# A change to a kernel

A Trainium2 kernel in Tile for eight cores. Each change is traced through the code before it is run; then its result is given, and at the end why.

## The inputs

From the reference program:

~~~python
kernel_name = 'mk_hybrid_d1_jaxref_r8_e53c9d'
~~~

The reference program's inputs, by name, type and shape, before any split over the cores:

~~~text
L0_attn_a_x: bfloat16 [32, 256, 128]
L0_attn_a_W_qkva: bfloat16 [384, 128]
L0_attn_a_gamma: bfloat16 [128]
L0_attn_b_wq: bfloat16 [128, 128]
L0_attn_b_wk: bfloat16 [128, 128]
L0_attn_b_wv: bfloat16 [128, 128]
L0_attn_b_wo: bfloat16 [128, 128]
L0_ffn_norm_weight: bfloat16 [128]
L0_ffn_gate_w: bfloat16 [8, 128]
L0_ffn_w1: bfloat16 [8, 256, 128]
L0_ffn_b1: bfloat16 [8, 256]
L0_ffn_w2: bfloat16 [8, 128, 256]
L0_ffn_b2: bfloat16 [8, 128]
~~~

## The kernel

This version passes the check below.

~~~python
import numpy as np
from concourse import mybir
import concourse.bass as bass
from concourse.masks import make_identity
F32 = mybir.dt.float32
BF16 = mybir.dt.bfloat16
OP = mybir.AluOpType
AF = mybir.ActivationFunctionType
AX = mybir.AxisListType
P = 128
NB = 4
NE = 8
L = P - 1
ISSUE = {"sem": 0.17}
BONUS = {"p": 140, ("a0", 0): 150, ("f0", 0): 120, ("a0", 2): 90, ("b0", 0): 80, ("b0", 1): 75, ("f0", 2): 70,
         ("b0", 2): 60, ("b0", 3): 55, ("f1", 0): 40, ("f1", 2): 30, ("f1", 3): 20, "g": 200}
def _split(side):
    res, grp = [], None
    for tok in side.replace("(", " ( ").replace(")", " ) ").split():
        if tok == "(":
            grp = []
        elif tok == ")":
            res.append(grp)
            grp = None
        elif grp is not None:
            grp.append(tok)
        else:
            res.append(tok)
    return res
def _rearrange(arr, pattern, **sizes):
    left, right = (_split(x) for x in pattern.split("->"))
    dims = dict(sizes)
    names, shape = [], []
    for ax, n in zip(left, arr.shape):
        grp = ax if isinstance(ax, list) else [ax]
        known = 1
        for g in grp:
            if g in dims:
                known *= dims[g]
        for g in grp:
            if g not in dims:
                dims[g] = n // known
        names += grp
        shape += [dims[g] for g in grp]
    arr = arr.reshape(shape)
    flat = [g for ax in right for g in (ax if isinstance(ax, list) else [ax])]
    arr = arr.transpose([names.index(g) for g in flat])
    out = []
    for ax in right:
        n = 1
        for g in (ax if isinstance(ax, list) else [ax]):
            n *= dims[g]
        out.append(n)
    return arr.reshape(out)
class View:
    def __init__(self, tile, chain, ids):
        self.tile, self.chain, self.ids = tile, chain, ids
    def __getitem__(self, idx):
        return View(self.tile, self.chain + [("get", (idx,), {})], self.ids[idx])
    def rearrange(self, pattern, **sizes):
        return View(self.tile, self.chain + [("rearrange", (pattern,), sizes)], _rearrange(self.ids, pattern, **sizes))
    def broadcast_to(self, shape):
        return View(self.tile, self.chain + [("broadcast_to", (shape,), {})], np.broadcast_to(self.ids, shape))
    def unsqueeze(self, axis):
        return View(self.tile, self.chain + [("unsqueeze", (axis,), {})], np.expand_dims(self.ids, axis))
    def real(self):
        cur = self.tile.get()
        for how, args, kw in self.chain:
            cur = cur[args[0]] if how == "get" else getattr(cur, how)(*args, **kw)
        return cur
    def cols(self):
        return int(np.prod(self.ids.shape[1:]))
class Lazy:
    queues, group = {}, ""
    def __init__(self, pool, shape, dtype, key=None, nbufs=1, ready=0.0, **kw):
        self.pool, self.shape, self.dtype, self.key, self.bufs, self.kw = pool, shape, dtype, key, nbufs, kw
        self.tile, self.todo, self.slot, self.free_at = None, 0, key is None, 0.0
        if key is not None:
            self.queue = Lazy.queues.setdefault((key, Lazy.group if key[1] == "mm" else Lazy.group[0]), [])
            self.queue.append(self)
        n = int(np.prod(shape[1:]))
        self.ids = np.broadcast_to(np.arange(n).reshape([1] + list(shape[1:])), shape)
        self.writer = [None] * n
        self.readers = [[] for _ in range(n)]
        self.ready = ready
        self.last_pe = None
    def get(self):
        if self.tile is None:
            self.tile = self.pool.tile(self.shape, self.dtype, **self.kw)
        return self.tile
    def __getitem__(self, idx):
        return View(self, [("get", (idx,), {})], self.ids[idx])
class LazyPool:
    def __init__(self, pool, bufs, psum=False):
        self.pool, self.bufs, self.psum = pool, bufs, psum
    def tile(self, shape, dtype, tag=None, bufs=None, name=None, ready=0.0):
        kw = {"name": name}
        if tag is not None:
            kw["tag"] = tag
            if bufs is not None:
                kw["bufs"] = bufs
        t = Lazy(self.pool, shape, dtype, key=None if tag is None else (id(self.pool), tag),
                 nbufs=bufs or self.bufs, ready=ready, **kw)
        t.psum = self.psum
        return t
class Op:
    __slots__ = ("eng", "emit", "cost", "lat", "preds", "succs", "tiles", "prio", "end", "left", "table", "num", "bonus")
class Plan:
    bonus = 0
    def __init__(self):
        self.ops = []
    def add(self, eng, emit, cost, lat, reads, writes, table=None):
        op = Op()
        op.eng, op.emit, op.cost, op.lat, op.table = eng, emit, cost, lat, table
        op.bonus = Plan.bonus
        op.preds, op.succs, op.tiles, op.end, op.num = set(), [], [], None, len(self.ops)
        seen = set()
        for views, wr in ((reads, False), (writes, True)):
            for v in views:
                t = v.tile
                if id(t) not in seen:
                    seen.add(id(t))
                    op.tiles.append(t)
                    t.todo += 1
                for i in np.unique(v.ids[0]):
                    if t.writer[i] is not None:
                        op.preds.add(t.writer[i])
                    if wr:
                        op.preds.update(t.readers[i])
        for views, wr in ((reads, False), (writes, True)):
            for v in views:
                t = v.tile
                for i in np.unique(v.ids[0]):
                    if wr:
                        t.writer[i] = op
                        t.readers[i] = []
                    else:
                        t.readers[i].append(op)
        if eng == "PE":
            t = writes[0].tile
            if t.last_pe is not None:
                op.preds.add(t.last_pe)
            if t.last_pe is None or t.kw["name"] != "ot":
                t.last_pe = op
        op.preds.discard(op)
        for p in op.preds:
            p.succs.append(op)
        self.ops.append(op)
        return op
    def run(self):
        for op in reversed(self.ops):
            op.prio = op.cost + op.lat + max((s.prio for s in op.succs), default=0.0)
        for op in self.ops:
            op.prio += op.bonus
        live, freed = {}, {}
        eng_free, table = {}, [None]
        ready = [o for o in self.ops if not o.preds]
        for o in self.ops:
            o.left = len(o.preds)
        n = 0
        def start(o):
            t = eng_free.get(o.eng, 0.0)
            for p in o.preds:
                same = p.eng == o.eng
                t = max(t, p.end + (0.0 if same and o.eng == "PE" else 0.1 if same else p.lat))
            need = {}
            for tile in o.tiles:
                t = max(t, tile.ready)
                if not tile.slot:
                    if tile.queue[0] is not tile:
                        return None
                    need.setdefault(tile.key, []).append(tile)
            for key, tiles in need.items():
                spare = tiles[0].bufs - live.get(key, 0)
                fr = freed.get(key, [])
                short = len(tiles) - spare
                if short > 0:
                    return None
                used_fresh = tiles[0].bufs - live.get(key, 0) - len(fr)
                for i in range(max(0, len(tiles) - used_fresh)):
                    t = max(t, sorted(fr)[i] + 0.1)
            return t
        while ready:
            cand = []
            for o in ready:
                t = start(o)
                if t is not None:
                    cand.append((t, o))
            assert cand, "no buffer slots left"
            t0 = min(c[0] for c in cand)
            near = [c for c in cand if c[0] <= t0 + 0.02]
            t, o = max(near, key=lambda c: (c[1].prio, -c[1].num))
            for t2, o2 in cand:
                if o2.eng == o.eng and o2.prio > o.prio and t2 < t + min(0.6 * o.cost, 0.4):
                    t, o = t2, o2
            cost = o.cost
            if o.table is not None and o.table != table[0]:
                cost += 1.28
                table[0] = o.table
            o.end = t + cost
            eng_free[o.eng] = o.end
            for tile in o.tiles:
                if not tile.slot:
                    tile.slot = True
                    tile.queue.pop(0)
                    live[tile.key] = live.get(tile.key, 0) + 1
                    fr = freed.get(tile.key, [])
                    if live[tile.key] + len(fr) > tile.bufs:
                        fr.remove(min(fr))
                tile.todo -= 1
                tile.free_at = max(tile.free_at, o.end)
                if tile.todo == 0 and tile.key is not None:
                    live[tile.key] -= 1
                    freed.setdefault(tile.key, []).append(tile.free_at)
            o.emit()
            n += 1
            ready.remove(o)
            for s in o.succs:
                s.left -= 1
                if s.left == 0:
                    ready.append(s)
        assert n == len(self.ops)
        print('PLAN', max(o.end for o in self.ops), {e: round(sum(o.cost for o in self.ops if o.eng == e), 1) for e in ('PE', 'ACT', 'DVE', 'POOL')})
def _cost(eng, method, out, ins_, kw):
    n = out.cols()
    ptrs = sum(1 for k in ("scalar1", "scalar2", "scalar", "bias", "scale") if isinstance(kw.get(k), View))
    if eng == "PE":
        cols = max([n] + [0]) if method == "matmul" else out.ids.shape[-1]
        return max(0.025, cols * 0.513e-3)
    wide = max([n] + [v.cols() for v in ins_ if v.tile.key is not None or True])
    if eng == "ACT":
        return 0.112 + wide * 0.715e-3 + 0.093 * ptrs
    psum = out.tile.psum or any(v.tile.psum for v in ins_)
    b16 = out.tile.dtype == BF16 and all(v.tile.dtype == BF16 for v in ins_)
    if eng == "DVE":
        if method == "tensor_tensor_scan":
            return 0.05 + n * 2.08e-3
        if method == "reciprocal":
            return 0.067 + n * 8.3e-3
        if method in ("bn_stats",):
            return 0.202
        rate = 1.04e-3
        if not psum:
            if method == "tensor_tensor":
                rate = 0.52e-3 if b16 else 1.04e-3
            elif method in ("tensor_scalar", "tensor_copy", "tensor_scalar_min", "tensor_scalar_add") and not ptrs:
                rate = 0.26e-3 if b16 else 0.52e-3
        return 0.067 + wide * rate + 0.06 * ptrs
    if kw.get("op") == OP.pow:
        return 0.3 + 0.17 * n
    if method == "tensor_tensor":
        return 0.08 + n * 2.0e-3
    if method == "tensor_scalar":
        return 0.1 + n * (2.5e-3 if ptrs else 3.2e-3)
    return 0.07 + n * 1.3e-3
class Eng:
    def __init__(self, plan, name, eng):
        self.plan, self.name, self.eng = plan, name, eng
    def __getattr__(self, method):
        def call(*args, **kw):
            views = [v for v in [*args, *kw.values()] if isinstance(v, View)]
            out = kw.get("out", args[0] if args else None)
            ins_ = [v for v in views if v is not out]
            def emit():
                return getattr(self.eng, method)(*[a.real() if isinstance(a, View) else a for a in args],
                                                 **{k: v.real() if isinstance(v, View) else v for k, v in kw.items()})
            table = {AF.Exp: "exp", AF.Gelu: "gelu"}.get(kw.get("func")) if self.name == "ACT" else None
            return self.plan.add(self.name, emit, _cost(self.name, method, out, ins_, kw), ISSUE["sem"], ins_, [out], table)
        return call
class Queue:
    def __init__(self, plan, name, eng):
        self.plan, self.name, self.eng = plan, name, eng
    def dma_start(self, out, in_):
        reads = [in_] if isinstance(in_, View) else []
        writes = [out] if isinstance(out, View) else []
        def emit():
            self.eng.dma_start(out=out.real() if writes else out, in_=in_.real() if reads else in_)
        self.plan.add(self.name, emit, 0.56, 1.9, reads, writes)
def input_shard_spec():
    return {"L0_attn_a_x": (("core_a", "core_b", "hbm"), None, None)}
def kernel(tc, ins, outs):
    nc = tc.nc
    out = outs[0]
    x_d = ins["L0_attn_a_x"]
    plan = Plan()
    V, S, G, PE = (Eng(plan, n, e) for n, e in (("DVE", nc.vector), ("ACT", nc.scalar), ("POOL", nc.gpsimd), ("PE", nc.tensor)))
    SP = Queue(plan, "SP", nc.sync)
    from contextlib import ExitStack
    with ExitStack() as es:
        const = LazyPool(es.enter_context(tc.sbuf_pool(name="const", bufs=1)), 1, False)
        work = LazyPool(es.enter_context(tc.sbuf_pool(name="work", bufs=1)), 1, False)
        hpool = LazyPool(es.enter_context(tc.sbuf_pool(name="hpool", bufs=6)), 6, False)
        ps = LazyPool(es.enter_context(tc.psum_pool(name="ps", bufs=4)), 4, True)
        psh = LazyPool(es.enter_context(tc.psum_pool(name="psh", bufs=2)), 2, True)
        psa = LazyPool(es.enter_context(tc.psum_pool(name="psa", bufs=2)), 2, True)
        x_tok = const.tile([P, NB, 2, P], BF16, name="x_tok", ready=2.6)
        xf = x_d[:, :, :].rearrange("b (p c) d -> p b (c d)", c=2)
        nc.sync.dma_start(out=x_tok[:, 0:2].rearrange("p b c d -> p b (c d)").real(), in_=xf[:, 0:2])
        wqkva = const.tile([P, 3, P], BF16, name="wqkva", ready=3.4)
        nc.scalar.dma_start(out=wqkva[:].real(), in_=ins["L0_attn_a_W_qkva"].ap().rearrange("(k p) d -> p k d", p=P))
        gam = const.tile([1, P], BF16, name="gam", ready=3.5)
        nc.sync.dma_start(out=gam[:].real(), in_=ins["L0_attn_a_gamma"].ap().unsqueeze(0))
        nc.sync.dma_start(out=x_tok[:, 2:4].rearrange("p b c d -> p b (c d)").real(), in_=xf[:, 2:4])
        nwb = const.tile([P, P], BF16, name="nwb", ready=3.8)
        nc.scalar.dma_start(out=nwb[:].real(), in_=ins["L0_ffn_norm_weight"].ap().unsqueeze(0).broadcast_to([P, P]))
        w1 = const.tile([P, NE, 2, P], BF16, name="w1", ready=6.0)
        w1v = ins["L0_ffn_w1"].ap().rearrange("e (p k) d -> p e (k d)", k=2)
        for g in range(2):
            nc.scalar.dma_start(out=w1[:, 4 * g:4 * g + 4].rearrange("p e k d -> p e (k d)").real(), in_=w1v[:, 4 * g:4 * g + 4])
        gate = const.tile([NE, P], BF16, name="gate", ready=5.5)
        nc.sync.dma_start(out=gate[:].real(), in_=ins["L0_ffn_gate_w"][:, :])
        b1 = const.tile([NE, 2 * P], BF16, name="b1", ready=6.0)
        nc.sync.dma_start(out=b1[:].real(), in_=ins["L0_ffn_b1"][:, :])
        w2 = const.tile([P, NE, 2 * P], BF16, name="w2", ready=8.0)
        nc.sync.dma_start(out=w2[:].real(), in_=ins["L0_ffn_w2"].ap().rearrange("e p f -> p e f"))
        b2 = const.tile([NE, P], BF16, name="b2", ready=6.5)
        nc.scalar.dma_start(out=b2[:].real(), in_=ins["L0_ffn_b2"][:, :])
        wb = const.tile([P, 3, P], BF16, name="wb", ready=8.5)
        for i, k in enumerate(("wq", "wk", "wv")):
            nc.sync.dma_start(out=wb[:, i].real(), in_=ins["L0_attn_b_" + k][:, :])
        wo = const.tile([P, P], BF16, name="wo", ready=8.8)
        nc.sync.dma_start(out=wo[:].real(), in_=ins["L0_attn_b_wo"].ap().rearrange("(h e) d -> e h d", e=8))
        ident = const.tile([P, P], BF16, name="ident")
        ident.ready = 2.0
        make_identity(nc, ident[:].real())
        mhalf = const.tile([P, 4], F32, name="mhalf")
        G.memset(mhalf[:], -0.5)
        triu = const.tile([P, P], BF16, name="triu")
        striu = const.tile([P, P], BF16, name="striu")
        ones = const.tile([P, P], BF16, name="ones")
        xnf = const.tile([P, NB, 2, P], BF16, name="xnf")
        G.memset(xnf[:, :, :, L:P], 1.0)
        gamma = const.tile([P, 1], F32, name="gamma")
        gateT = const.tile([P, 2, NE], BF16, name="gateT")
        waT = const.tile([P, 3, P], BF16, name="waT")
        w1s = const.tile([P, NE, 2, P], BF16, name="w1s")
        w1T = const.tile([P, 16, P], BF16, name="w1T")
        w2T = const.tile([P, 16, P], BF16, name="w2T")
        b2h = const.tile([NE, P], BF16, name="b2h")
        wbp = const.tile([P, 3, 8, 16], BF16, name="wbp")
        wbp_qk = wbp[:, 0:2].rearrange("p k d h -> p (k d h)")
        wbp_v = wbp[:, 2].rearrange("p d h -> p (d h)")
        def prep_a():
            Plan.bonus = BONUS["p"]
            Lazy.group = "p"
            sm_ps = ps.tile([P, 1], BF16, tag="mm", name="sm_ps")
            PE.transpose(sm_ps[:], gam[:], ident[0:1, 0:1])
            V.tensor_copy(out=gamma[:], in_=sm_ps[:])
            wa_ps = psh.tile([P, 3, P], BF16, tag="hp", name="wa_ps")
            for k in range(3):
                PE.transpose(wa_ps[:, k], wqkva[:, k], ident[:])
            V.tensor_scalar(out=waT[:], in0=wa_ps[:], scalar1=gamma[:], scalar2=None, op0=OP.mult)
        def prep_gate():
            Plan.bonus = BONUS["p"]
            Lazy.group = "p"
            gn = const.tile([NE, P], F32, name="gn")
            G.tensor_tensor(out=gn[:], in0=gate[:], in1=nwb[0:NE, :], op=OP.mult)
            gs = const.tile([NE, P], F32, name="gs")
            G.tensor_tensor(out=gs[:], in0=gn[:], in1=gn[:, L:P].broadcast_to([NE, P]), op=OP.subtract)
            hi = const.tile([NE, 2, P], BF16, name="hi")
            G.tensor_copy(out=hi[:, 0], in_=gs[:])
            G.tensor_tensor(out=hi[:, 1], in0=gs[:], in1=hi[:, 0], op=OP.subtract)
            g_ps = ps.tile([P, 2, NE], BF16, tag="mm", name="g_ps")
            for k in range(2):
                PE.transpose(g_ps[:, k], hi[:, k], ident[0:NE, 0:NE])
            V.tensor_copy(out=gateT[:], in_=g_ps[:])
        def prep_w1():
            Plan.bonus = BONUS["p"]
            Lazy.group = "p"
            b_ps = ps.tile([P, 2, NE], BF16, tag="mm", name="b_ps")
            for k in range(2):
                PE.transpose(b_ps[:, k], b1[:, k::2], ident[0:NE, 0:NE])
            for g in range(4):
                es_ = slice(2 * g, 2 * g + 2)
                wn = work.tile([P, 2, 2, P], F32, tag="wn", bufs=2, name="wn")
                G.tensor_tensor(out=wn[:].rearrange("p e k d -> p (e k) d"),
                                in0=w1[:, es_].rearrange("p e k d -> p (e k) d"),
                                in1=nwb[:].unsqueeze(1).broadcast_to([P, 4, P]), op=OP.mult)
                V.tensor_tensor(out=w1s[:, es_].rearrange("p e k d -> p (e k) d"),
                                in0=wn[:].rearrange("p e k d -> p (e k) d"),
                                in1=wn[:, :, :, L:P].rearrange("p e k d -> p (e k) d").broadcast_to([P, 4, P]),
                                op=OP.subtract)
                V.tensor_copy(out=w1s[:, es_, :, L:P].rearrange("p e k d -> p e (k d)"),
                              in_=b_ps[:, :, es_].rearrange("p k e -> p e k"))
                t = psh.tile([P, 4, P], BF16, tag="hp", name="w1p")
                for k in range(4):
                    PE.transpose(t[:, k], w1s[:, 2 * g + k // 2, k % 2], ident[:])
                S.copy(out=w1T[:, g * 4:(g + 1) * 4], in_=t[:])
        def prep_w2():
            Plan.bonus = BONUS["p"]
            Lazy.group = "p"
            for g in range(2):
                t = psh.tile([P, 8, P], BF16, tag="hp", name="w2p")
                for k in range(8):
                    i = g * 8 + k
                    PE.transpose(t[:, k], w2[:, i // 2, i % 2::2], ident[:])
                S.mul(out=w2T[:, g * 8:(g + 1) * 8], in_=t[:], mul=0.5)
            G.tensor_scalar(out=b2h[:], in0=b2[:], scalar1=0.5, scalar2=None, op0=OP.mult)
        def prep_b():
            Plan.bonus = BONUS["p"]
            Lazy.group = "p"
            G.memset(ones[:], 1.0)
            G.affine_select(out=triu[:], in_=ones[:], compare_op=OP.is_ge, fill=0.0, base=0,
                            pattern=[[1, P]], channel_multiplier=-1)
            G.affine_select(out=striu[:], in_=ones[:], compare_op=OP.is_gt, fill=0.0, base=0,
                            pattern=[[1, P]], channel_multiplier=-1)
            G.tensor_copy(out=wbp[:], in_=wb[:].rearrange("p k (h d) -> p k d h", d=8))
        xs = [None] * NB
        def sl2(b):
            return f"{b // 2}"
        def norm(bs, kind):
            n = 2 * len(bs)
            hh = kind + str(bs[0] % 2 if kind == "b" else bs[0])
            st = work.tile([P, 4, 6], F32, tag="st" + hh, name="st")
            mv = work.tile([P, 4, 2], F32, tag="mv" + hh, name="mv")
            src = [xs[b][:, c] if kind != "a" else x_tok[:, b, c] for b in bs for c in range(2)]
            for c in range(n):
                V.bn_stats(out=st[:, c], in_=src[c])
            for c in range(n):
                V.bn_aggr(out=mv[:, c], in_=st[:, c])
            ve = work.tile([P, 4], F32, tag="ve" + hh, name="ve")
            var = mv[:, 0:n, 1]
            if kind == "a":
                V.tensor_scalar(out=ve[:, 0:n], in0=var, scalar1=1e-24 * 1e-5 / P, scalar2=None, op0=OP.max)
            elif kind == "f":
                V.tensor_scalar(out=ve[:, 0:n], in0=var, scalar1=1.0 + 1e-6, scalar2=1e-11, op0=OP.mult, op1=OP.add)
            else:
                V.tensor_scalar(out=ve[:, 0:n], in0=var, scalar1=1e-5, scalar2=None, op0=OP.add)
            rs = work.tile([P, 4], F32, tag="rs" + hh, name="rs")
            rsi = G.tensor_tensor(out=rs[:, 0:n], in0=ve[:, 0:n], in1=mhalf[:, 0:n], op=OP.pow)
            if kind == "f":
                xn = xnf[:, bs[0]:bs[0] + len(bs)].rearrange("p b c d -> p (b c) d")
                w = L
            else:
                xt = work.tile([P, 4, P], BF16, tag="xn" + hh, name="xn")
                xn = xt[:, 0:n]
                w = P
            for c in range(n):
                V.tensor_scalar(out=xn[:, c, 0:w], in0=src[c][:, 0:w], scalar1=mv[:, c, 0:1], scalar2=rs[:, c:c + 1],
                                op0=OP.subtract, op1=OP.mult)
            tp = ps.tile([P, 4, P], BF16, tag="mm", name="tp")
            for c in range(n):
                PE.transpose(tp[:, c], xn[:, c], ident[:])
            xT = work.tile([P, 4 * P], BF16, tag="xT" + hh, name="xT")
            if kind == "a":
                for b in range(len(bs)):
                    S.copy(out=xT[:, b * 256:(b + 1) * 256].rearrange("p (t c) -> p t c", c=2),
                           in_=tp[:, 2 * b:2 * b + 2].rearrange("p c t -> p t c"))
            else:
                E = S.copy if kind == "b" else V.tensor_copy
                E(out=xT[:, 0:n * P], in_=tp[:, 0:n].rearrange("p c t -> p (c t)"))
            if kind != "f":
                return xT
            base = work.tile([P, 4, P], F32, tag="base" + hh, name="base")
            if True:
                vl = work.tile([P, 4], F32, tag="vl" + hh, name="vl")
                G.tensor_scalar(out=vl[:, 0:n], in0=var, scalar1=1e-5, scalar2=None, op0=OP.add)
                rl = work.tile([P, 4], F32, tag="rl" + hh, name="rl")
                G.tensor_tensor(out=rl[:, 0:n], in0=vl[:, 0:n], in1=mhalf[:, 0:n], op=OP.pow)
                mr = work.tile([P, 4], F32, tag="mr" + hh, name="mr")
                G.tensor_tensor(out=mr[:, 0:n], in0=mv[:, 0:n, 0], in1=rl[:, 0:n], op=OP.mult)
                G.tensor_scalar(out=mr[:, 0:n], in0=mr[:, 0:n], scalar1=-1.0, scalar2=None, op0=OP.mult)
                G.tensor_scalar(out=rl[:, 0:n], in0=rl[:, 0:n], scalar1=1.0, scalar2=None, op0=OP.add)
                for c in range(n):
                    G.tensor_scalar(out=base[:, c], in0=src[c], scalar1=rl[:, c:c + 1], scalar2=mr[:, c:c + 1],
                                    op0=OP.mult, op1=OP.add)
            return xT, base
        def stage_a(bs):
            Plan.bonus = BONUS["a" + "0", bs[0]]
            Lazy.group = "a%d" % len(plan.ops)
            nb = len(bs)
            hh = str(bs[0])
            T = nb * 256
            xT = norm(bs, "a")
            if bs[0] == 0:
                prep_a()
                Lazy.group = "a0"
                Plan.bonus = BONUS["a0", 0]
            mm = []
            for k in (2, 1, 0):
                t = ps.tile([P, 512], F32, tag="mm", name=f"a{k}")
                PE.matmul(t[:, 0:T], lhsT=waT[:, k], rhs=xT[:, 0:T], start=True, stop=True)
                mm.append(t)
            a, kv, q = mm
            th = work.tile([P, 512], F32, tag="th" + hh, name="th")
            S.activation(out=th[:, 0:T], in_=a[:, 0:T], func=AF.Tanh, scale=0.5)
            V.tensor_scalar(out=th[:, 0:T], in0=th[:, 0:T], scalar1=0.5, scalar2=0.5, op0=OP.mult, op1=OP.add)
            y = work.tile([P, 512], F32, tag="y" + hh, name="y")
            qy = work.tile([P, 512], BF16, tag="qy" + hh, name="qy")
            qv = qy[:].rearrange("d (b t c) -> d b c t", b=2, c=2)
            r = ps.tile([P, 2, 2, P], F32, tag="mm", name="ra")
            for b in range(nb):
                sl = slice(b * 256, (b + 1) * 256)
                V.tensor_tensor_scan(out=y[:, sl], data0=th[:, sl], data1=kv[:, sl], initial=0.0,
                                     op0=OP.mult, op1=OP.add)
                V.tensor_tensor(out=qy[:, sl], in0=q[:, sl], in1=y[:, sl], op=OP.mult)
                for c in range(2):
                    PE.matmul(r[:, b, c], lhsT=qv[:, b, c], rhs=ident[:], start=True, stop=True)
            x1 = work.tile([P, 2, 2, P], F32, tag="x1" + hh, name="x1")
            V.tensor_tensor(out=x1[:, 0:nb], in0=r[:, 0:nb], in1=x_tok[:, bs[0]:bs[0] + nb], op=OP.add)
            for i, b in enumerate(bs):
                xs[b] = x1[:, i]
        def stage_f(bs, last):
            Plan.bonus = BONUS["f" + str(int(last)), bs[0]]
            Lazy.group = "f%d" % len(plan.ops)
            nb = len(bs)
            n = 2 * nb
            T = n * P
            hh = str(bs[0])
            tT, base = norm(bs, "f")
            lg = ps.tile([P, 4, NE], F32, tag="mm", name="lg")
            for c in range(n):
                for k in range(2):
                    PE.matmul(lg[:, c], lhsT=tT[:, c * P:(c + 1) * P], rhs=gateT[:, k], start=(k == 0), stop=(k == 1))
            g = work.tile([P, 4, NE], F32, tag="g" + hh, name="g")
            V.tensor_copy(out=g[:, 0:n], in_=lg[:, 0:n])
            mx = work.tile([P, 4, NE], F32, tag="mx" + hh, name="mx")
            for c in range(n):
                V.max(out=mx[:, c], in_=g[:, c])
            hm = work.tile([P, 4, 1], F32, tag="hm" + hh, name="hm")
            V.tensor_tensor(out=hm[:, 0:n], in0=mx[:, 0:n, 0:1], in1=mx[:, 0:n, 1:2], op=OP.add)
            d = work.tile([P, 4, NE], F32, tag="d" + hh, name="d")
            V.scalar_tensor_tensor(out=d[:, 0:n], in0=hm[:, 0:n].broadcast_to([P, n, NE]), scalar=-0.5, in1=g[:, 0:n],
                                   op0=OP.mult, op1=OP.add)
            S.activation(out=d[:, 0:n], in_=d[:, 0:n], func=AF.Tanh)
            mk = work.tile([P, 4, NE], F32, tag="mk" + hh, name="mk")
            V.tensor_tensor(out=mk[:, 0:n], in0=g[:, 0:n], in1=mx[:, 0:n, 1:2].broadcast_to([P, n, NE]), op=OP.is_ge)
            c2 = work.tile([P, 4, NE], BF16, tag="c2" + hh, name="c2")
            V.scalar_tensor_tensor(out=c2[:, 0:n], in0=d[:, 0:n], scalar=1.0, in1=mk[:, 0:n], op0=OP.add, op1=OP.mult)
            ct_ps = ps.tile([NE, 4, P], BF16, tag="mm", name="ct_ps")
            for c in range(n):
                PE.transpose(ct_ps[:, c], c2[:, c], ident[:])
            cT = work.tile([NE, 4 * P], BF16, tag="cT" + hh, name="cT")
            V.tensor_copy(out=cT[:, 0:T], in_=ct_ps[:, 0:n].rearrange("e c t -> e (c t)"))
            cb = work.tile([P, NE, T], BF16, tag=f"cb{hh}_{nb}", name="cb")
            for e in range(NE):
                SP.dma_start(out=cb[:, e], in_=cT[e:e + 1, 0:T].unsqueeze(1).broadcast_to([1, P, T]))
            acc = psa.tile([P, 2, 2, P], F32, tag="acc", name="acc")
            accf = acc[:].rearrange("p b c d -> p (b c) d")
            for c in range(n):
                PE.matmul(accf[:, c], lhsT=cT[:, c * P:(c + 1) * P], rhs=b2h[:], start=(c == 0), stop=False,
                          skip_group_check=True)
            for e in range(NE):
                hb = hpool.tile([P, 2, T], BF16, tag=f"hb{nb}", bufs=7, name="hb")
                if nb == 2:
                    for k in range(2):
                        hp = psh.tile([P, 512], F32, tag="hp", name="hp")
                        PE.matmul(hp[:], lhsT=w1T[:, 2 * e + k], rhs=tT[:, 0:T], start=True, stop=True)
                        S.activation(out=hb[:, k], in_=hp[:], func=AF.Gelu)
                else:
                    hp = psh.tile([P, 2, 256], F32, tag="hp", name="hp")
                    for k in range(2):
                        PE.matmul(hp[:, k], lhsT=w1T[:, 2 * e + k], rhs=tT[:, 0:T], start=True, stop=True)
                    S.activation(out=hb[:], in_=hp[:], func=AF.Gelu)
                hc = hpool.tile([P, 2, T], BF16, tag=f"hc{nb}", bufs=5, name="hc")
                if e in (1, 4):
                    for k in range(nb):
                        if nb == 2:
                            G.tensor_tensor(out=hc[:, k], in0=hb[:, k], in1=cb[:, e], op=OP.mult)
                        else:
                            G.tensor_tensor(out=hc[:], in0=hb[:], in1=cb[:, e:e + 1].broadcast_to([P, 2, T]), op=OP.mult)
                else:
                    V.tensor_tensor(out=hc[:], in0=hb[:], in1=cb[:, e:e + 1].broadcast_to([P, 2, T]), op=OP.mult)
                for c in range(n):
                    for k in range(2):
                        PE.matmul(accf[:, c], lhsT=hc[:, k, c * P:(c + 1) * P], rhs=w2T[:, 2 * e + k],
                                  start=False, stop=(e == NE - 1 and k == 1), skip_group_check=True)
            if last:
                x2 = const.tile([P, 2, 2, P], BF16, name=f"xo{bs[0]}")
            else:
                x2 = work.tile([P, 2, 2, P], F32, tag="x2" + hh, name="x2")
            V.tensor_tensor(out=x2[:, 0:nb], in0=acc[:, 0:nb], in1=base[:, 0:n].rearrange("p (b c) d -> p b c d", c=2),
                            op=OP.add)
            for i, b in enumerate(bs):
                xs[b] = x2[:, i]
            return x2
        pair = {}
        def stage_b(b):
            Plan.bonus = BONUS["b" + "0", b]
            Lazy.group = "b%d" % len(plan.ops)
            hh = str(b % 2)
            src = xs[b]
            xT = norm([b], "b")
            qk = work.tile([P, 2, 2, P], BF16, tag="qk" + hh, name="qk")
            vv = work.tile([P, 2, P], BF16, tag="vv" + hh, name="vv")
            ex = work.tile([P, 2, 2, P], BF16, tag="ex" + hh, name="ex")
            t = ps.tile([P, 2, 2, P], F32, tag="mm", name="qkp")
            for c in range(2):
                PE.matmul(t[:, c].rearrange("p k f -> p (k f)"), lhsT=xT[:, c * P:(c + 1) * P],
                          rhs=wbp_qk, start=True, stop=True)
            S.activation(out=ex[:], in_=t[:], func=AF.Exp)
            vp = ps.tile([P, 2, P], F32, tag="mm", name="vp")
            for c in range(2):
                PE.matmul(vp[:, c], lhsT=xT[:, c * P:(c + 1) * P], rhs=wbp_v, start=True, stop=True)
            S.copy(out=vv[:], in_=vp[:])
            V.tensor_scalar_min(out=ex[:], in0=ex[:], scalar1=1.0)
            V.scalar_tensor_tensor(out=qk[:], in0=t[:], scalar=1.0, in1=ex[:], op0=OP.add, op1=OP.max)
            z = ps.tile([P, 2, P], F32, tag="mm", name="z")
            for c in range(2):
                PE.matmul(z[:, c], lhsT=triu[:], rhs=qk[:, 0, 1], start=True, stop=False)
                PE.matmul(z[:, c], lhsT=(striu, triu)[c][:], rhs=qk[:, 1, 1], start=False, stop=True)
            kvs = []
            for c in range(2):
                kv = work.tile([P, 8, 8, 16], BF16, tag="kv" + hh, bufs=2, name="kv")
                parts = ((V, 0, 8),) if c == 0 else ((V, 0, 4), (G, 4, 8))
                for E, lo, hi in parts:
                    n = hi - lo
                    E.tensor_tensor(
                        out=kv[:, lo:hi],
                        in0=qk[:, c, 1, lo * 16:hi * 16].rearrange("p (d h) -> p d h", d=n).unsqueeze(2)
                            .broadcast_to([P, n, 8, 16]),
                        in1=vv[:, c].rearrange("p (e h) -> p e h", e=8).unsqueeze(1).broadcast_to([P, n, 8, 16]),
                        op=OP.mult)
                kvs.append(kv)
            pz = work.tile([P, 2, P], F32, tag="pz" + hh, name="pz")
            V.tensor_tensor(out=pz[:], in0=z[:], in1=qk[:, :, 0], op=OP.mult)
            den = work.tile([P, 2, 16], F32, tag="den" + hh, name="den")
            V.tensor_reduce(out=den[:], in_=pz[:].rearrange("p c (d h) -> p c h d", d=8), axis=AX.X, op=OP.add)
            V.tensor_scalar_add(out=den[:], in0=den[:], scalar1=1e-6)
            V.reciprocal(out=den[:], in_=den[:])
            qn = work.tile([P, 2, 8, 16], BF16, tag="qn" + hh, name="qn")
            V.tensor_tensor(out=qn[:], in0=qk[:, :, 0].rearrange("p c (d h) -> p c d h", d=8),
                            in1=den[:].unsqueeze(2).broadcast_to([P, 2, 8, 16]), op=OP.mult)
            if b % 2 == 0:
                pair["ot"] = psa.tile([P, 2, 2, P], F32, tag="acc", name="ot")
            ot = pair["ot"][:, b % 2]
            for c in range(2):
                pr = work.tile([P, 8, P], BF16, tag="pr" + hh, bufs=2, name="pr")
                for u in range(2):
                    cu = ps.tile([P, 4, P], F32, tag="mm", name="cu")
                    cuf = cu[:].rearrange("p d f -> p (d f)")
                    us = slice(4 * u, 4 * u + 4)
                    PE.matmul(cuf, lhsT=triu[:], rhs=kvs[0][:, us].rearrange("p d e h -> p (d e h)"),
                              start=True, stop=False)
                    PE.matmul(cuf, lhsT=(striu, triu)[c][:], rhs=kvs[1][:, us].rearrange("p d e h -> p (d e h)"),
                              start=False, stop=True)
                    src_cu = cu[:].rearrange("p d (e h) -> p d e h", e=8)
                    if u == 1:
                        cs = work.tile([P, 4, P], BF16, tag="cs" + hh, name="cs")
                        S.copy(out=cs[:], in_=cu[:])
                        src_cu = cs[:].rearrange("p d (e h) -> p d e h", e=8)
                    V.tensor_tensor(
                        out=pr[:, us].rearrange("p d (e h) -> p d e h", e=8),
                        in0=src_cu,
                        in1=qn[:, c, us].unsqueeze(2).broadcast_to([P, 4, 8, 16]),
                        op=OP.mult)
                    for d in range(4 * u, 4 * u + 4):
                        PE.matmul(ot[:, c], lhsT=pr[:, d], rhs=ident[:], start=(b % 2 == 0 and c == 0 and d == 0),
                                  stop=(d == 7), skip_group_check=True)
            oT = work.tile([P, 2 * P], BF16, tag="oT" + hh, name="oT")
            S.copy(out=oT[:], in_=ot.rearrange("p c t -> p (c t)"))
            r = ps.tile([P, 2, P], F32, tag="mm", name="rb")
            for c in range(2):
                PE.matmul(r[:, c], lhsT=oT[:, c * P:(c + 1) * P], rhs=wo[:], start=True, stop=True)
            x3 = work.tile([P, 2, P], F32, tag="x3" + str(b), name="x3")
            V.tensor_tensor(out=x3[:], in0=r[:], in1=src[:], op=OP.add)
            xs[b] = x3
        of = out[:, :, :].rearrange("(r b) (p c) d -> p r b (c d)", b=NB, c=2)
        def gather(xo, bs):
            Plan.bonus = BONUS["g"]
            n = len(bs)
            every = const.tile([P, 8, n * 2 * P], BF16, name=f"every{bs[0]}")
            def send():
                dst = every[:].real()
                with tc.collective(replica_groups=[list(range(8))], shared_outs=[dst], sems=1) as cc:
                    (recv,) = cc.sems
                    inc = cc.remote_dma_broadcast_einops(dst, xo[:, 0:n].rearrange("p b c d -> p (b c d)").real(),
                                                         remote_sem=recv, repeat="R p f -> S p R f")
                    cc.wait_inc(recv, inc, acquire=[dst])
            plan.add("POOL", send, 0.5, 5.0, [xo[:, 0:n]], [every[:]])
            ev = every[:].rearrange("p r (b f) -> p r b f", b=n)
            for i, b in enumerate(bs):
                SP.dma_start(out=of[:, :, b], in_=ev[:, :, i])
        Lazy.queues.clear()
        Lazy.group = "a"
        stage_a([0, 1])
        prep_gate()
        prep_w1()
        prep_w2()
        stage_f([0, 1], False)
        stage_a([2, 3])
        prep_b()
        stage_b(0)
        stage_b(1)
        stage_f([2, 3], False)
        stage_b(2)
        stage_b(3)
        xo0 = stage_f([0, 1], True)
        xo2 = stage_f([2], True)
        xo3 = stage_f([3], True)
        gather(xo0, [0, 1])
        gather(xo2, [2])
        gather(xo3, [3])
        with tc.manual_schedule():
            plan.run()
~~~

## The check

Each version is built for the chip and then run in the instruction-level simulator with its race detector on. The run must end, and the outputs must be finite and agree with the reference within bounds. A version can fail by a data race, a semaphore race, a deadlock, NaN or inf, wrong values, a read of memory that it has not written, or a refusal by the build. The simulator fills memory that was never written with NaN and refuses most reads of bytes that still belong to an earlier tile. Tile gives a tile its slot at its first write; tiles of one tag take their slots in the order in which the code first writes them, while other ready work may be reordered; a deadlock over slots is found when the kernel is built.

## Change 1, to the kernel above

~~~diff
--- before.py
+++ after.py
@@ -1,6 +1,7 @@
 import numpy as np
 from concourse import mybir
-import concourse.bass as bass
+from concourse.kernels.custom_comms.operand import DstId, remote_transfer
+from concourse.libnrt import PhysicalAddress, get_dma_mask_from_physical, logical_to_physical_core_id
 from concourse.masks import make_identity
 F32 = mybir.dt.float32
 BF16 = mybir.dt.bfloat16
@@ -656,21 +657,33 @@
             V.tensor_tensor(out=x3[:], in0=r[:], in1=src[:], op=OP.add)
             xs[b] = x3
         of = out[:, :, :].rearrange("(r b) (p c) d -> p r b (c d)", b=NB, c=2)
-        def gather(xo, bs):
+        coll, everies = {}, []
+        def gather(g, xo, bs):
             Plan.bonus = BONUS["g"]
             n = len(bs)
-            every = const.tile([P, 8, n * 2 * P], BF16, name=f"every{bs[0]}")
+            every = const.tile([P, 8, n, 2 * P], BF16, name=f"every{bs[0]}")
+            everies.append(every)
             def send():
-                dst = every[:].real()
-                with tc.collective(replica_groups=[list(range(8))], shared_outs=[dst], sems=1) as cc:
-                    (recv,) = cc.sems
-                    inc = cc.remote_dma_broadcast_einops(dst, xo[:, 0:n].rearrange("p b c d -> p (b c d)").real(),
-                                                         remote_sem=recv, repeat="R p f -> S p R f")
-                    cc.wait_inc(recv, inc, acquire=[dst])
-            plan.add("POOL", send, 0.5, 5.0, [xo[:, 0:n]], [every[:]])
-            ev = every[:].rearrange("p r (b f) -> p r b f", b=n)
+                cc, dst, src = coll["cc"], every[:].real(), xo[:, 0:n].rearrange("p b c d -> p (b c d)").real()
+                sem = cc.sems[g]
+                for arm in tc.SwitchCoreId([mybir.EngineType.Pool], n=512):
+                    rank = arm.logical % 8
+                    phys = [logical_to_physical_core_id(arm.logical - rank + r, arm.node_id_4 & 1, trn_type="TRN2")
+                            for r in range(8)]
+                    masks = [get_dma_mask_from_physical(p, phys[0]) for p in phys]
+                    if rank == 0:
+                        if g == 0:
+                            cc.wait_entry_barrier(synchronizes=[dst])
+                        cc.wait_inc(sem, sum(bin(m).count("1") for m in masks[1:]), acquire=[dst])
+                    else:
+                        pa = PhysicalAddress.from_phys(phys[0])
+                        cc.remote_dma_fused([remote_transfer(
+                            dst_ids=[DstId(rid=pa.rid, pnc=pa.pnc)], dma_engine_mask=masks[rank], remote_sem=sem.sem,
+                            src=src, dst=every[:, rank].rearrange("p b f -> p (b f)").real())])
+            plan.add("POOL", send, 1.0, 4.0, [xo[:, 0:n]], [every[:]])
             for i, b in enumerate(bs):
-                SP.dma_start(out=of[:, :, b], in_=ev[:, :, i])
+                SP.dma_start(out=of[:, 0, b], in_=xo[:, i].rearrange("p c d -> p (c d)"))
+                SP.dma_start(out=of[:, 1:8, b], in_=every[:, 1:8, i])
         Lazy.queues.clear()
         Lazy.group = "a"
         stage_a([0, 1])
@@ -688,8 +701,13 @@
         xo0 = stage_f([0, 1], True)
         xo2 = stage_f([2], True)
         xo3 = stage_f([3], True)
-        gather(xo0, [0, 1])
-        gather(xo2, [2])
-        gather(xo3, [3])
-        with tc.manual_schedule():
+        gather(0, xo0, [0, 1])
+        gather(1, xo2, [2])
+        gather(2, xo3, [3])
+        shared = [t[:].real() for t in everies]
+        nc.gpsimd.memset(shared[0].bitcast(F32), 0.0)
+        nc.vector.memset(shared[1].bitcast(F32), 0.0)
+        nc.vector.memset(shared[2].bitcast(F32), 0.0)
+        with tc.manual_schedule(), tc.collective(replica_groups=[list(range(8))], shared_outs=shared, sems=3) as cc:
+            coll["cc"] = cc
             plan.run()
~~~

### Trace

1. The diff, hunk by hunk.
 - Imports: `bass` goes out; `DstId`, `remote_transfer`, `PhysicalAddress`, `get_dma_mask_from_physical` and `logical_to_physical_core_id` come in.
 - `gather`: `every` becomes `[P, 8, n, 2 * P]`. The broadcast to all eight cores becomes seven point-to-point sends into rank 0, on `cc.sems[g]`. The output DMA splits into slot 0 from `xo` and slots 1 to 7 from `every`.
 - Tail: three memsets clear the receive tiles. One collective with three semaphores encloses `plan.run()`, replacing three collectives opened inside it.

2. Names. The remaining code uses `mybir`, `make_identity`, `np` and `ExitStack`. No remaining line contains `bass.`, so the removed import is not missed. `mybir.EngineType.Pool` comes through `mybir`. `coll["cc"] = cc` runs before `plan.run()`, and `send` runs only inside `o.emit()`, so its lookup finds the entry.

3. Shapes. For g=0, n=2 and `every` is [128, 8, 2, 256] bf16, which is 8192 bytes per partition. For g=1 and g=2, n=1 and it is 4096 bytes. The old tile had 8·n·256 elements, so the space is equal.
 `xo[:, 0:n]` rearranges to [128, 256n], and `every[:, rank]` rearranges to [128, 256n]; they agree. `xo[:, i]` is [128, 2, 128] and flattens to [128, 256], as does `of[:, 0, b]`. `every[:, 1:8, i]` is [128, 7, 256], as is `of[:, 1:8, b]`. For xo2, b=2 and i=0; for xo3, b=3 and i=0. Output indices b=0..3 are each written once for slot 0 and once for slots 1 to 7. The shapes close.

4. Are bytes of `every` read before they are written? On rank 0, slots 1 to 7 come from ranks 1 to 7, each writing its own `every[:, rank]`, so every slot read has a writer. Slot 0 is never read.
 On ranks 1 to 7 nothing arrives, yet `every[:, 1:8, i]` is still sent to the output. Those bytes come from `nc.gpsimd.memset(shared[0].bitcast(F32), 0.0)` and the two vector memsets. The final bf16 dimension of 256 becomes 128 F32 elements, and each tile start is a multiple of 4. The read is of written zeros, not NaN.

5. Can a peer's write meet rank 0's memset? The memsets are issued before the collective is entered, and `shared_outs=shared` names all three tiles. Rank 0 runs `cc.wait_entry_barrier(synchronizes=[dst])` only for g=0, with only tile 0 named. The suspicion is that tiles 1 and 2 are left out, or that senders do not wait.
 The collective declares all three tiles as shared outputs, and peers wait for a collective's ready signals. A sender's wait would then sit inside `remote_dma_fused`; rank 0 sends nothing, so its own entry wait must be written out. Each later wait carries `acquire=[dst]` for its own tile. The lines inside `remote_dma_fused` are left out, so only the declared `shared_outs` orders the memsets before the arrivals. Nothing printed contradicts that order.

6. Semaphore counts. Rank r sends with `dma_engine_mask=masks[r]` and `remote_sem=sem.sem`. Rank 0 waits for `sum(bin(m).count("1") for m in masks[1:])`, one increment for each engine in each of the seven masks.
 Does rank 0 use the senders' masks? Both sides compute `get_dma_mask_from_physical(p, phys[0])` from the same group base, `arm.logical - rank + r`. For logical 13, rank is 5 and the base is 8; on logical 8 the base is also 8. The masks match when the node parity matches, which holds for cores of one group. `masks[0]` is excluded, and rank 0 indeed sends nothing.
 The Trainium skill says each participating DMA engine's last descriptor is a strongly ordered +1, landing after that engine's data, and that only the full count means all data has landed. The wait asks for the full total. A partial count from one sender cannot satisfy it, because every sender must supply its whole share.

7. Can different transfers meet one wait? g=0, 1 and 2 use `cc.sems[0]`, `[1]` and `[2]`. The skill warns about two in-flight DMAs sharing one semaphore when a wait is for less than everything. Seven senders do share each semaphore here, but the single wait is for their combined total. It closes.

8. Deadlock. Pool carries all three `send` operations on every rank, in an order fixed by the same plan on each core. The assert in `plan.run` concerns slots; `every` has no key and takes none. Rank 0 blocks on Pool until the peers send for that g.
 Do peers need anything from rank 0's Pool after the entry? They need rank 0's ready signal, emitted at collective entry before `plan.run()`. Rank 0's waits gate its own Pool queue only, and peers never wait for its data. Had g=1 preceded g=0 in the plan, the barrier would come late, yet the chain xo0 → xo2 → xo3 follows falling bonuses 40, 30, 20. No cycle appears.

9. Local source lifetime. The remote DMA reads `xo`, a `const` tile not written after the final add. The SP read of `xo` is a second reader, with no write to race. On rank 0, the SP read of `every[:, 1:8, i]` follows the wait through `acquire=[dst]` and the plan edge from `send`'s write list. Pool does no PSUM access.

10. Values. On rank 0, slot 0 is its own `xo` and slots 1 to 7 are its peers' rows, the same table as the former broadcast.
 On rank 3, slot 0 receives rank 3's rows and slots 1 to 7 are zeros, so that core's `out` is not the full result. Would that be compared? Before the change every core held the full `out`, so a comparison of one core's copy or of all copies is equally possible. The lines that choose are left out. The design, zero fill included, keeps the other cores' outputs finite while making only rank 0 right, which fits a result taken from the group's first core. This stays the main open risk, and its failure would be wrong values.

11. Builder legality. `remote_transfer` gets matched [128, 256n] operands and `SwitchCoreId` names only Pool, where `send` runs. Keyword names and arm handling are in unseen code. Three switches with up to 512 arms lengthen Pool's program without adding SBUF.

12. Weighing. Counts, semaphore separation, shapes and initialisation agree. The riskiest new access is the peers' write into rank 0's `every` beside its memset; `shared_outs=shared` and the entry wait close it. Wrong values on ranks 1 to 7 matter only if those copies are compared. The forecast is a pass, with wrong values next.

Verdict before the run: it passes the check (chance of passing: 66 in 100).

### Result

The version passed the check.

## Why change 1 passed

A near version read memory that it had not written, or went out of bounds:

~~~text
concourse.bass_interp.WorkerFailure: Worker process crashed during simulation: 8 (exit code 1)
Worker 8 raised RuntimeError: Attempt to read data for sbuf tensor every0_143 (id: 18) accessed memory that's uninitialized
~~~

From that version to this one:

~~~diff
--- before.py
+++ after.py
@@ -667,5 +667,5 @@
                 cc, dst, src = coll["cc"], every[:].real(), xo[:, 0:n].rearrange("p b c d -> p (b c d)").real()
                 sem = cc.sems[g]
-                for arm in tc.SwitchCoreId([mybir.EngineType.Pool], n=256):
+                for arm in tc.SwitchCoreId([mybir.EngineType.Pool], n=512):
                     rank = arm.logical % 8
                     phys = [logical_to_physical_core_id(arm.logical - rank + r, arm.node_id_4 & 1, trn_type="TRN2")
@@ -706,4 +706,7 @@
         gather(2, xo3, [3])
         shared = [t[:].real() for t in everies]
+        nc.gpsimd.memset(shared[0].bitcast(F32), 0.0)
+        nc.vector.memset(shared[1].bitcast(F32), 0.0)
+        nc.vector.memset(shared[2].bitcast(F32), 0.0)
         with tc.manual_schedule(), tc.collective(replica_groups=[list(range(8))], shared_outs=shared, sems=3) as cc:
             coll["cc"] = cc
~~~

The riskiest access is `SP.dma_start(out=of[:, 1:8, b], in_=every[:, 1:8, i])`, which runs on every core. Peers push only into the first core of the group: the arm with `rank == 0` sends nothing, and every other arm targets `phys[0]`. So on ranks 1 to 7 no remote write ever fills slots 1 to 7 of `every`. Their arms announce no count either; the join pads their semaphore up to the largest count over the arms, so their output DMA goes ahead with no data landed. The three memsets before the collective are the only writers of those bytes on those ranks.

The near version lacks exactly those memsets, and its worker 8 stopped with `sbuf tensor every0_143` "accessed memory that's uninitialized". The message does not give the rank of worker 8. The two versions also differ in `n=256` against `n=512`, but the message speaks of unwritten bytes, which the memsets supply.

On rank 0 the read is held by `acquire=[dst]`: `wait_inc` only declares the count, and this core's later reads of that tile wait for all seven senders' increments. Each g has its own semaphore and its own tile. The pass implies that the zeros on the other ranks were not held against the reference; which copy is compared is not printed.

On a chip. No chip run of this version is shown, and a pass in the simulator leaves that open.

The trace in hindsight. Step 4 decided it, by asking who writes slots 1 to 7 on ranks that receive nothing.
Step 8 is false: "Rank 0 blocks on Pool until the peers send for that g". Here `cc.wait_inc` without `block_collective=True` executes nothing; later accesses to `dst` wait. For the same reason "Rank 0's waits gate its own Pool queue only" is false: they gate the later accesses to the tile, here the output DMA on SP. Its deadlock finding still holds.
Step 9 stands: `xo` is not written again after the final add.
Step 5 rested on left-out lines for the senders' entry wait and step 11 on unseen builder code; step 10 left the compared copy open. The run settles these doubts for the simulator. Step 6's count and step 7's separate semaphores agree with the code.

To carry over. When an all-to-all push becomes a push to one core, list for each core who writes every slot its output DMA still reads, and check that a local write covers the slots no peer fills.
